# A change to a kernel

A Trainium2 kernel in raw Bass. Each change is traced through the code before it is run; then its result is given, and at the end why.

## The inputs

From the reference program:

~~~python
kernel_name = 'mk_dlrm_tower_d1_rec_r8_57a5f0'
~~~

The reference program's inputs, by name, type and shape:

~~~text
dense_ctx: float32 [1024, 16]
ids: int32 [1024, 16]
tbl_0: float32 [1250, 256]
tbl_1: float32 [1250, 256]
tbl_2: float32 [1250, 256]
tbl_3: float32 [12500, 256]
tbl_4: float32 [12500, 256]
tbl_5: float32 [1000, 256]
tbl_6: float32 [12500, 256]
tbl_7: float32 [1250, 256]
tbl_8: float32 [12500, 256]
tbl_9: float32 [12500, 256]
tbl_10: float32 [1250, 256]
tbl_11: float32 [1250, 256]
tbl_12: float32 [12500, 256]
tbl_13: float32 [1250, 256]
tbl_14: float32 [12500, 256]
tbl_15: float32 [1250, 256]
W_top1: float32 [64, 512]
b_top1: float32 [512]
W_top2: float32 [512, 256]
b_top2: float32 [256]
W_top3: float32 [256, 1]
L0_rec_Ws: float32 [3, 16, 256]
L0_rec_bs: float32 [3, 16]
~~~

## The kernel

This version passes the check below.

~~~python
import concourse.bass as bass
from concourse import mybir
from contextlib import ExitStack
def dlrm_tower(nc, dense_ctx, ids, tables, W_top1, b_top1, W_top2, b_top2, W_top3, layer_W, layer_b, out):
    fp32 = mybir.dt.float32
    i32 = mybir.dt.int32
    ALU = mybir.AluOpType
    ACT = mybir.ActivationFunctionType
    AX = mybir.AxisListType
    B, F = ids.shape
    L, O, E = layer_W.shape
    T = B // 128
    H = E // 128
    HB = H * 128
    D = dense_ctx.shape[1]
    C1 = W_top1.shape[1] // 128
    C2 = W_top2.shape[1] // 128
    KIN = L * O + D
    G8 = 128 // O
    NP = F // 2
    POOL_ROWS = [(0, 1, 15), (4, 5, 11), (12, 13, 3), (13, 14, 2), (14, 15, 1)]
    VEC_FIELDS = [11, 10, 9, 8, 7, 6, 5, 3, 2, 1]
    QUAD = 4
    RING_1 = 44
    RING = 44
    vec_segments = []
    at = 0
    for f in VEC_FIELDS:
        g, left = f + 1, F - 1 - f
        while left:
            n = min(left, RING_1 - at) if at < RING_1 else left
            vec_segments.append((f, g, n, at if at < RING_1 else at - RING_1, at))
            g, left, at = g + n, left - n, at + n
    VEC_PAIRS = at
    POOL_PAIRS = sum(n for _, _, n in POOL_ROWS)
    assert VEC_PAIRS + POOL_PAIRS == F * (F - 1) // 2 and VEC_PAIRS - RING_1 == RING
    NV = len(vec_segments)
    NPOOL = len(POOL_ROWS)
    VQ, PQ = VEC_PAIRS // QUAD, POOL_PAIRS // QUAD
    DIAG, V0, PROJ, P0, V1, P1, V2, V3, V4, V5 = range(10)
    USES = 10
    SETS = {DIAG: [("d", q) for q in range(4)], V0: [("v", q) for q in range(0, 4)],
            P0: [("p", q) for q in range(0, 4)], V1: [("v", q) for q in range(4, 8)],
            P1: [("p", q) for q in range(4, PQ)], V2: [("v", q) for q in range(8, 12)],
            V3: [("v", q) for q in range(12, 16)], V4: [("v", q) for q in range(16, 20)],
            V5: [("v", q) for q in range(20, VQ)]}
    ORDER = sorted(SETS)
    NS = len(ORDER)
    RELUED = 5
    SQUARES = 2
    FPS = F // SQUARES
    OPERANDS = [5, 4, 3, 2, 1, 0]
    NOP = len(OPERANDS)
    def set_pairs(u):
        return QUAD * len(SETS[u]) // 4
    def last_segment(f_list):
        return max(i for i, s in enumerate(vec_segments) if s[0] in f_list)
    freed_after = [last_segment([f for f in VEC_FIELDS if f // 2 == n]) + 1 for n in OPERANDS]
    def segments_before_quad(q):
        need = QUAD * (q + 1)
        return min(i for i, s in enumerate(vec_segments) if s[4] + s[2] >= need) + 1
    def pool_rows_before_quad(q):
        total = 0
        for i, (_, _, n) in enumerate(POOL_ROWS):
            total += n
            if total >= QUAD * (q + 1):
                return i + 1
    def ring_guard(seg):
        _, _, n, slot, number = seg
        first_turn = number < RING_1
        readers = []
        for u, quads in SETS.items():
            for kind, q in quads:
                if kind != "v":
                    continue
                for s in range(QUAD * q, QUAD * q + QUAD):
                    turn1 = s < RING_1
                    if turn1 != first_turn and slot <= (s if turn1 else s - RING_1) < slot + n:
                        readers.append(u)
        return (1 if first_turn else 0), max(readers) if readers else None
    CH = 4
    OC = O // CH
    def count(per_tile, t, n):
        return per_tile * (t + 2) + n
    ctx = ExitStack()
    with ctx:
        def sb(name, shape, dt=fp32):
            return ctx.enter_context(nc.sbuf_tensor(name, shape, dt))
        def ps(name, shape):
            return ctx.enter_context(nc.psum_tensor(name, shape, fp32))
        def sem(name):
            return ctx.enter_context(nc.semaphore(name))
        ids_sb = sb("ids_sb", [128, 2, F], i32)
        X = [sb(f"X{p}", [128, F, E]) for p in range(2)]
        XT = [sb(f"XT{p}", [128, F, HB]) for p in range(2)]
        vec_pairs = sb("vec_pairs", [128, RING, HB])
        pool_pairs = sb("pool_pairs", [128, POOL_PAIRS, HB])
        squares = sb("squares", [128, F, HB])
        relued = sb("relued", [128, RELUED, 512])
        partial = sb("partial", [128, 4, 128])
        proj = sb("proj", [128, 4, 128])
        cross = sb("cross", [128, O, F * F])
        mlp_in = [sb(f"mlp_in{p}", [128, KIN]) for p in range(2)]
        mlp_inT = sb("mlp_inT", [KIN, 128])
        hidden1 = sb("hidden1", [128, C1, 128])
        hidden2 = sb("hidden2", [128, C2, 128])
        tick_word = sb("tick_word", [1, 1])
        y_row = sb("y_row", [1, 2, 128])
        ident = sb("ident", [128, 128])
        pick_in_32 = sb("pick_in_32", [128, 32])
        spread32 = sb("spread32", [O, 4, 32])
        layer_rows = sb("layer_rows", [L * O, E])
        bias_in = sb("bias_in", [O, 1])
        WT = sb("WT", [128, H, 64])
        bias0 = sb("bias0", [128, 2])
        bias12 = sb("bias12", [128, 2 * O])
        w1 = sb("w1", [KIN, C1, 128])
        w2 = sb("w2", [128, C1, C2 * 128])
        w3 = sb("w3", [128, C2])
        b1 = sb("b1", [128, C1])
        b2 = sb("b2", [128, C2])
        turn_bank = ps("turn_bank", [128, 512])
        operand_bank = [ps(f"operand_bank{i}", [128, 512]) for i in range(2)]
        work_bank = [ps(f"work_bank{i}", [128, 512]) for i in range(2)]
        sum_bank = ps("sum_bank", [128, 512])
        proj_bank = ps("proj_bank", [128, 512])
        misc_bank = ps("misc_bank", [128, 512])
        z0_ps = misc_bank[:, 0:O]
        mlp_inT_ps = misc_bank[0:KIN, 128:256]
        ids_in = [sem(f"ids_in{p}") for p in range(2)]
        dense_in = [sem(f"dense_in{p}") for p in range(2)]
        y_out = [sem(f"y_out{p}") for p in range(2)]
        gathered = [sem(f"gathered{f}") for f in range(F)]
        weights_in = sem("weights_in")
        mlp_weights_in = sem("mlp_weights_in")
        tick = sem("tick")
        const_pool = sem("const_pool")
        const_vec = sem("const_vec")
        setup_vec = sem("setup_vec")
        setup_pe = sem("setup_pe")
        setup_act = sem("setup_act")
        turned = sem("turned")
        xt_ready = sem("xt_ready")
        operand_ready = sem("operand_ready")
        vec_done = sem("vec_done")
        pool_done = sem("pool_done")
        squared = sem("squared")
        work_filled = sem("work_filled")
        work_drained = sem("work_drained")
        set_summed = sem("set_summed")
        sums_copied = sem("sums_copied")
        z0_ready = sem("z0_ready")
        z0_kept = sem("z0_kept")
        proj_ready = sem("proj_ready")
        crossed = sem("crossed")
        cross_summed = sem("cross_summed")
        mlp_pe = sem("mlp_pe")
        mlp_act = sem("mlp_act")
        MA = C1 + C2 + 2
        block = ctx.enter_context(nc.Block())
        def steps(step):
            step(0, 0, 0, True, True, False)
            with nc_loop[0](0, (T - 2) // 2) as i:
                step(2 * i + 1, 1, i, True, True, True)
                step(2 * i + 2, 0, i, True, True, True)
            step(T - 1, 1, (T - 2) // 2, True, False, True)
            step(T, 0, (T - 2) // 2, False, False, True)
        nc_loop = [None]
        @block.sync
        def _(sp):
            def fetch_ids(t, p, first):
                if not first:
                    sp.wait_ge(turned, NP * (t - 1))
                sp.dma_start(ids_sb[:, p, :], ids[bass.ds(t * 128, 128), :]).then_inc(ids_in[p], 16)
            def fetch_dense(t, p, first):
                if not first:
                    sp.wait_ge(mlp_pe, count(4, t - 2, 1))
                sp.dma_start(mlp_in[p][:, L * O:KIN],
                             dense_ctx[bass.ds(t * 128, 128), :]).then_inc(dense_in[p], 16)
            fetch_ids(0, 0, True)
            fetch_ids(1, 1, True)
            sp.dma_start(layer_rows[:, :], layer_W.rearrange("l o e -> (l o) e")).then_inc(weights_in, 16)
            sp.dma_start(bias12[:, :], layer_b.rearrange("l o -> (l o)")[None, O:L * O]
                         .to_broadcast([128, 2 * O])).then_inc(weights_in, 16)
            with nc.allow_non_contiguous_dma(reason="16 biases, once"):
                sp.dma_start(bias_in[:, :], layer_b[0:1, :].rearrange("l o -> o l")).then_inc(weights_in, 16)
            fetch_dense(0, 0, True)
            fetch_dense(1, 1, True)
            sp.dma_start(w1[:, :, :], W_top1.rearrange("k (c n) -> k c n", n=128)).then_inc(mlp_weights_in, 16)
            sp.dma_start(w2[:, :, :], W_top2.rearrange("(c k) n -> k c n", k=128)).then_inc(mlp_weights_in, 16)
            with nc.allow_non_contiguous_dma(reason="768 biases and 256 weights, once"):
                sp.dma_start(w3[:, :], W_top3.rearrange("(c k) o -> k (c o)", k=128)).then_inc(mlp_weights_in, 16)
                sp.dma_start(b1[:, :], b_top1.rearrange("(c k) -> k c", k=128)).then_inc(mlp_weights_in, 16)
                sp.dma_start(b2[:, :], b_top2.rearrange("(c k) -> k c", k=128)).then_inc(mlp_weights_in, 16)
            fetch_ids(2, 0, False)
            fetch_ids(3, 1, False)
            with sp.Fori(0, (T - 4) // 2) as i:
                fetch_dense(2 * i + 2, 0, False)
                fetch_ids(2 * i + 4, 0, False)
                fetch_dense(2 * i + 3, 1, False)
                fetch_ids(2 * i + 5, 1, False)
            fetch_dense(T - 2, 0, False)
            fetch_dense(T - 1, 1, False)
        @block.gpsimd
        def _(pool):
            def take_waits(n):
                pool.wait_ge(const_pool, 2)
                if not (isinstance(n, int) and n == 0):
                    pool.wait_ge(tick, n)
                pool.tensor_tensor(tick_word[:, :], ident[0:1, 0:1], ident[0:1, 0:1], ALU.mult).then_inc(tick, 1)
            def gathers(t, p, k):
                first = isinstance(k, int) and k == 0
                pool.wait_ge(ids_in[p], 16 * (k + 1))
                if not first:
                    for f in range(F):
                        pool.wait_ge(gathered[f], 16 * t)
                    pool.wait_ge(turned, NP * (t - 1))
                    pool.wait_ge(operand_ready, NOP * (t - 2) + OPERANDS.index(F // 4) + 1)
                    take_waits(2 * (t - 2))
                elif t == 1:
                    for f in range(F):
                        pool.wait_ge(gathered[f], 16)
                for f in reversed(range(F)):
                    if f == F // 2 - 1 and not first:
                        pool.wait_ge(operand_ready, NOP * (t - 1))
                        take_waits(2 * (t - 2) + 1)
                    pool.indirect_dma_start(
                        X[p][:, f, :], None, tables[f][:, :],
                        bass.IndirectOffsetOnAxis(ap=ids_sb[:, p, f:f + 1], axis=0)).then_inc(gathered[f], 16)
            def pairs(t, p):
                at = 0
                pool.wait_ge(xt_ready, NP * (t + 1))
                if not (isinstance(t, int) and t == 0):
                    pool.wait_ge(work_filled, USES * t)
                for f, g, n in POOL_ROWS:
                    pool.tensor_tensor(pool_pairs[:, at:at + n, :],
                                       XT[p][:, f:f + 1, :].to_broadcast([128, n, HB]),
                                       XT[p][:, g:g + n, :], ALU.mult).then_inc(pool_done, 1)
                    at += n
            pool.memset(ident[:, :], 0.0).then_inc(const_pool, 1)
            gathers(0, 0, 0)
            pool.wait_ge(const_pool, 1)
            pool.affine_select(out=ident[:, :], in_=ident[:, :], compare_op=ALU.not_equal, fill=1.0,
                               base=0, pattern=[[-1, 128]], channel_multiplier=1).then_inc(const_pool, 1)
            gathers(1, 1, 0)
            pairs(0, 0)
            with pool.Fori(0, (T - 2) // 2) as i:
                gathers(2 * i + 2, 0, i + 1)
                pairs(2 * i + 1, 1)
                gathers(2 * i + 3, 1, i + 1)
                pairs(2 * i + 2, 0)
            pairs(T - 1, 1)
        @block.scalar
        def _(act):
            def turn_copy(t, p, n, first=False):
                m = NP - 1 - n
                act.wait_ge(turned, NP * t + m + 1)
                if m == 0 and not first:
                    act.wait_ge(vec_done, NV * (t - 1))
                    act.wait_ge(pool_done, NPOOL * (t - 1))
                    act.wait_ge(squared, SQUARES * (t - 1))
                    act.wait_ge(work_filled, USES * (t - 2) + PROJ + 1)
                act.activation(XT[p][:, 2 * n:2 * n + 2, :], turn_bank[:, :], ACT.Copy).then_inc(xt_ready, 1)
            def square(t, p, i, first):
                if i == 0:
                    act.wait_ge(xt_ready, NP * (t + 1))
                    if not first:
                        act.wait_ge(work_filled, USES * (t - 1) + DIAG + 1)
                act.activation(squares[:, i * FPS:(i + 1) * FPS, :], XT[p][:, i * FPS:(i + 1) * FPS, :],
                               ACT.Square).then_inc(squared, 1)
            def relu_set(t, u, first):
                s = ORDER.index(u)
                act.wait_ge(work_filled, USES * t + u + 1)
                if s >= RELUED:
                    act.wait_ge(set_summed, NS * t + s - RELUED + 1)
                elif not first:
                    act.wait_ge(set_summed, NS * t)
                cols = 128 * set_pairs(u)
                twice = u != DIAG
                act.activation(relued[:, s % RELUED, 0:cols], work_bank[u % 2][:, 0:cols], ACT.Relu,
                               bias=bias0[:, 1:2] if twice else bias0[:, 0:1],
                               scale=2.0 if twice else 1.0).then_inc(work_drained, 1)
            def copy_sums(t):
                act.wait_ge(set_summed, NS * (t + 1))
                act.activation(partial[:, :, :], sum_bank[:, :], ACT.Copy).then_inc(sums_copied, 1)
            def copy_proj(t, first):
                act.wait_ge(work_filled, USES * t + PROJ + 1)
                if not first:
                    act.wait_ge(proj_ready, t)
                act.activation(proj[:, :, :], work_bank[PROJ % 2][:, :], ACT.Copy).then_inc(work_drained, 1)
            def sum_cross(t, p, l, c):
                act.wait_ge(crossed, count(2 * CH, t, CH * l + c + 1))
                for o in range(OC * c, OC * c + OC):
                    last = act.activation(cross[:, o, :], cross[:, o, :], ACT.Relu,
                                          bias=bias12[:, O * l + o:O * l + o + 1],
                                          accum_out=mlp_in[p][:, O * (l + 1) + o:O * (l + 1) + o + 1])
                last.then_inc(cross_summed, 1)
            def mlp(t, p, k, part):
                act.wait_ge(mlp_pe, count(4, t, part + 1))
                if part == 0:
                    act.activation(mlp_inT[:, :], mlp_inT_ps, ACT.Copy).then_inc(mlp_act, 1)
                elif part == 1:
                    for c in range(C1):
                        act.activation(hidden1[:, c, :], turn_bank[:, c * 128:(c + 1) * 128], ACT.Relu,
                                       bias=b1[:, c:c + 1]).then_inc(mlp_act, 1)
                elif part == 2:
                    for c in range(C2):
                        act.activation(hidden2[:, c, :], turn_bank[:, c * 128:(c + 1) * 128], ACT.Relu,
                                       bias=b2[:, c:c + 1]).then_inc(mlp_act, 1)
                else:
                    act.wait_ge(y_out[p], 16 * (k + 1))
                    act.activation(y_row[0:1, p, :], turn_bank[0:1, 256:384], ACT.Copy).then_inc(mlp_act, 1)
                    act.wait_ge(mlp_act, count(MA, t, MA))
                    act.dma_start(out[bass.ds(t * 128, 128), :].rearrange("b o -> o b"),
                                  y_row[0:1, p, :]).then_inc(y_out[p], 16)
            def step(t, p, k, front, fetch, back):
                first = isinstance(t, int) and t == 0
                q = 1 - p
                if back:
                    copy_sums(t - 1)
                if front:
                    relu_set(t, DIAG, first)
                if back:
                    sum_cross(t - 1, q, 0, 0)
                    sum_cross(t - 1, q, 0, 1)
                if front:
                    relu_set(t, V0, first)
                if back:
                    sum_cross(t - 1, q, 0, 2)
                    sum_cross(t - 1, q, 0, 3)
                if fetch:
                    turn_copy(t + 1, q, 7, first)
                    turn_copy(t + 1, q, 6)
                if front:
                    copy_proj(t, first)
                if fetch:
                    turn_copy(t + 1, q, 5)
                if front:
                    relu_set(t, P0, first)
                    relu_set(t, V1, first)
                if fetch:
                    turn_copy(t + 1, q, 4)
                if front:
                    relu_set(t, P1, first)
                    relu_set(t, V2, first)
                if back:
                    sum_cross(t - 1, q, 1, 0)
                    sum_cross(t - 1, q, 1, 1)
                if fetch:
                    turn_copy(t + 1, q, 3)
                    turn_copy(t + 1, q, 2)
                if back:
                    sum_cross(t - 1, q, 1, 2)
                    sum_cross(t - 1, q, 1, 3)
                if fetch:
                    turn_copy(t + 1, q, 1)
                    turn_copy(t + 1, q, 0)
                if back:
                    mlp(t - 1, q, k, 0)
                    mlp(t - 1, q, k, 1)
                if fetch:
                    square(t + 1, q, 0, False)
                if back:
                    mlp(t - 1, q, k, 2)
                if front:
                    relu_set(t, V3, first)
                if fetch:
                    square(t + 1, q, 1, False)
                if back:
                    mlp(t - 1, q, k, 3)
                if front:
                    relu_set(t, V4, first)
                    relu_set(t, V5, first)
            act.wait_ge(setup_pe, 1)
            act.wait_ge(const_vec, 1)
            for h in range(H):
                act.activation(WT[:, h, 0:O], work_bank[0][:, 48 * h:48 * h + O], ACT.Copy).then_inc(setup_act, 1)
                act.activation(WT[:, h, 2 * O:4 * O], work_bank[0][:, 48 * h + O:48 * h + 3 * O],
                               ACT.Copy).then_inc(setup_act, 1)
            for i in range(2):
                act.activation(bias0[:, i:i + 1], work_bank[0][:, 128:129], ACT.Copy,
                               scale=1.0 + i).then_inc(setup_act, 1)
            act.wait_ge(setup_act, 6)
            act.wait_ge(mlp_weights_in, 80)
            act.nop().then_inc(cross_summed, 2 * 2 * CH)
            act.nop().then_inc(mlp_act, 2 * MA)
            for p in range(2):
                act.nop().then_inc(y_out[p], 16)
            for n in reversed(range(NP)):
                turn_copy(0, 0, n, True)
            for i in range(SQUARES):
                square(0, 0, i, True)
            nc_loop[0] = act.Fori
            steps(step)
            for p in range(2):
                act.wait_ge(y_out[p], 16 * (T // 2 + 1))
        @block.tensor
        def _(pe):
            def turn(t, p, n, first=False):
                m = NP - 1 - n
                for f in (2 * n + 1, 2 * n):
                    pe.wait_ge(gathered[f], 16 * (t + 1))
                if not (first and m == 0):
                    pe.wait_ge(xt_ready, NP * t + m)
                if m == 0 and not first:
                    pe.wait_ge(mlp_act, count(MA, t - 3, MA))
                for i in range(2):
                    for h in range(H):
                        last = pe.transpose(turn_bank[:, 256 * i + 128 * h:256 * i + 128 * h + 128],
                                            X[p][:, 2 * n + i, 128 * h:128 * h + 128], ident[:, :])
                last.then_inc(turned, 1)
            def operand(t, p, m, first=False):
                n = OPERANDS[m]
                if m >= 2:
                    pe.wait_ge(vec_done, NV * t + freed_after[m - 2])
                elif not first:
                    pe.wait_ge(vec_done, NV * (t - 1) + freed_after[NOP - 2 + m])
                for f in (2 * n, 2 * n + 1):
                    pe.wait_ge(gathered[f], 16 * (t + 1))
                for i in range(2):
                    for h in range(H):
                        last = pe.transpose(
                            operand_bank[m % 2][:, 256 * i + 128 * h:256 * i + 128 * h + 128],
                            X[p][:, 2 * n + i, 128 * h:128 * h + 128], ident[:, :])
                last.then_inc(operand_ready, 1)
            def wait_work_bank(t, u, first):
                if not (first and u < 2):
                    pe.wait_ge(work_drained, USES * t + u - 1)
            def contract(t, u, first):
                wait_work_bank(t, u, first)
                for kind in ("v", "p", "d"):
                    quads = [q for k, q in SETS[u] if k == kind]
                    if quads and kind == "v":
                        pe.wait_ge(vec_done, NV * t + segments_before_quad(quads[-1]))
                    elif quads and kind == "p":
                        pe.wait_ge(pool_done, NPOOL * t + pool_rows_before_quad(quads[-1]))
                    elif quads:
                        pe.wait_ge(squared, SQUARES * (t + 1))
                for h in range(H):
                    n = set_pairs(u)
                    for j in range(4):
                        kind, q = SETS[u][n * j // QUAD]
                        slot = QUAD * q + n * j % QUAD
                        if kind == "v" and slot >= RING_1:
                            slot -= RING_1
                        src = {"v": vec_pairs, "p": pool_pairs, "d": squares}[kind]
                        last = pe.matmul(work_bank[u % 2][32 * j:32 * j + 32, 0:128 * n], WT[:, h, 0:32],
                                         src[:, slot:slot + n, 128 * h:128 * h + 128],
                                         start=(h == 0), stop=(h == H - 1))
                last.then_inc(work_filled, 1)
            def add_sets(t, uses, first):
                s = ORDER.index(uses[-1])
                pe.wait_ge(work_drained, USES * t + uses[-1] + 1)
                if uses[0] == ORDER[0] and not first:
                    pe.wait_ge(sums_copied, t)
                for u in uses:
                    s = ORDER.index(u)
                    j = s % 4
                    cols = 128 * set_pairs(u)
                    pe.matmul(sum_bank[32 * j:32 * j + 32, 0:cols], pick_in_32[:, :], relued[:, s % RELUED, 0:cols],
                              start=(s < 4), stop=(s + 4 >= NS)).then_inc(set_summed, 1)
            def project(t, p, first):
                wait_work_bank(t, PROJ, first)
                for h in range(H):
                    for j in range(4):
                        last = pe.matmul(work_bank[PROJ % 2][32 * j:32 * j + 32, :], WT[:, h, 32:64],
                                         XT[p][:, 4 * j:4 * j + 4, 128 * h:128 * h + 128],
                                         start=(h == 0), stop=(h == H - 1))
                last.then_inc(work_filled, 1)
            def turn_proj(t):
                pe.wait_ge(work_drained, USES * t + PROJ + 1)
                pe.wait_ge(crossed, count(2 * CH, t - 1, 2 * CH))
                for i in range(4):
                    last = pe.transpose(proj_bank[:, 128 * i:128 * i + 128], proj[:, i, :], ident[:, :])
                last.then_inc(proj_ready, 1)
            def finish_z0(t):
                pe.wait_ge(sums_copied, t + 1)
                pe.wait_ge(z0_kept, count(1, t - 1, 1))
                for k in range(4):
                    last = pe.matmul(z0_ps, partial[:, k, :], pick_in_32[:, 0:O], start=(k == 0), stop=(k == 3))
                last.then_inc(z0_ready, 1)
            def mlp(t, p, k, part):
                if part == 0:
                    pe.wait_ge(cross_summed, count(2 * CH, t, 2 * CH))
                    pe.wait_ge(z0_kept, count(1, t, 1))
                    pe.wait_ge(dense_in[p], 16 * (k + 1))
                    pe.matmul(mlp_inT_ps, mlp_in[p][:, :], ident[:, :], start=True, stop=True).then_inc(mlp_pe, 1)
                elif part == 1:
                    pe.wait_ge(mlp_act, count(MA, t, 1))
                    pe.wait_ge(xt_ready, NP * T if isinstance(t, int) and t >= T - 2 else NP * (t + 3))
                    for c in range(C1):
                        last = pe.matmul(turn_bank[:, c * 128:(c + 1) * 128], w1[:, c, :], mlp_inT[:, :],
                                         start=True, stop=True)
                    last.then_inc(mlp_pe, 1)
                elif part == 2:
                    pe.wait_ge(mlp_act, count(MA, t, 1 + C1))
                    for m in range(C2):
                        for c in range(C1):
                            last = pe.matmul(turn_bank[:, m * 128:(m + 1) * 128], w2[:, c, m * 128:(m + 1) * 128],
                                             hidden1[:, c, :], start=(c == 0), stop=(c == C1 - 1))
                    last.then_inc(mlp_pe, 1)
                else:
                    pe.wait_ge(mlp_act, count(MA, t, 1 + C1 + C2))
                    for m in range(C2):
                        last = pe.matmul(turn_bank[0:1, 256:384], w3[:, m:m + 1], hidden2[:, m, :],
                                         start=(m == 0), stop=(m == C2 - 1))
                    last.then_inc(mlp_pe, 1)
            def step(t, p, k, front, fetch, back):
                first = isinstance(t, int) and t == 0
                q = 1 - p
                if back:
                    finish_z0(t - 1)
                if front and not first:
                    operand(t, p, 2)
                if front:
                    contract(t, DIAG, first)
                    contract(t, V0, first)
                if front and not first:
                    operand(t, p, 3)
                if fetch:
                    turn(t + 1, q, 7)
                if front:
                    project(t, p, first)
                if fetch:
                    turn(t + 1, q, 6)
                    turn(t + 1, q, 5)
                if front:
                    operand(t, p, 4)
                    contract(t, P0, first)
                    contract(t, V1, first)
                if fetch:
                    turn(t + 1, q, 4)
                if front:
                    add_sets(t, (DIAG, V0, P0, V1), first)
                    contract(t, P1, first)
                    operand(t, p, 5)
                    contract(t, V2, first)
                if fetch:
                    turn(t + 1, q, 3)
                    turn(t + 1, q, 2)
                if front:
                    turn_proj(t)
                if fetch:
                    turn(t + 1, q, 1)
                    turn(t + 1, q, 0)
                if back:
                    mlp(t - 1, q, k, 0)
                    mlp(t - 1, q, k, 1)
                if fetch:
                    operand(t + 1, q, 0)
                if back:
                    mlp(t - 1, q, k, 2)
                if front:
                    contract(t, V3, first)
                if back:
                    mlp(t - 1, q, k, 3)
                if front:
                    contract(t, V4, first)
                if fetch:
                    operand(t + 1, q, 1)
                if front:
                    contract(t, V5, first)
                    add_sets(t, (P1, V2, V3, V4), first)
                    add_sets(t, (V5,), first)
            pe.wait_ge(const_pool, 2)
            pe.wait_ge(const_vec, 1)
            pe.wait_ge(weights_in, 48)
            for h in range(H):
                pe.transpose(work_bank[0][:, 48 * h:48 * h + 48], layer_rows[:, 128 * h:128 * h + 128],
                             ident[0:L * O, 0:L * O])
            pe.matmul(work_bank[0][:, 128:129], spread32[:, :, :], bias_in[:, :], start=True,
                      stop=True).then_inc(setup_pe, 1)
            pe.nop().then_inc(mlp_pe, 2 * 4)
            pe.wait_ge(setup_act, 6)
            for n in reversed(range(NP)):
                turn(0, 0, n, True)
                if n in OPERANDS[0:4]:
                    operand(0, 0, OPERANDS.index(n), True)
            pe.wait_ge(mlp_weights_in, 80)
            nc_loop[0] = pe.Fori
            steps(step)
        @block.vector
        def _(vec):
            def segments(t, p, fields, first):
                for i, seg in enumerate(vec_segments):
                    f, g, n, slot, _ = seg
                    if f not in fields:
                        continue
                    m = OPERANDS.index(f // 2)
                    vec.wait_ge(operand_ready, NOP * t + m + 1)
                    vec.wait_ge(xt_ready, NP * t + NP - (g // 2))
                    back, use = ring_guard(seg)
                    if use is not None and not (first and back):
                        vec.wait_ge(work_filled, USES * (t - back) + use + 1)
                    col = 256 * (f % 2)
                    vec.tensor_tensor(vec_pairs[:, slot:slot + n, :],
                                      operand_bank[m % 2][:, None, col:col + HB].to_broadcast([128, n, HB]),
                                      XT[p][:, g:g + n, :], ALU.mult).then_inc(vec_done, 1)
            def keep_z0(t, p):
                vec.wait_ge(z0_ready, t + 1)
                vec.wait_ge(mlp_pe, count(4, t - 2, 1))
                vec.tensor_copy(mlp_in[p][:, 0:O], z0_ps).then_inc(z0_kept, 1)
            def cross_products(t, p, l):
                if l == 0:
                    vec.wait_ge(z0_kept, count(1, t, 1))
                    vec.wait_ge(proj_ready, t + 1)
                    vec.wait_ge(cross_summed, count(2 * CH, t - 1, 2 * CH))
                else:
                    vec.wait_ge(cross_summed, count(2 * CH, t, CH))
                z = mlp_in[p][:, None, O * l:O * l + O, None].to_broadcast([128, OC, O, F])
                P = proj_bank[:, :].rearrange("p (x l o) -> p l o x", l=2, o=O)
                for c in range(CH):
                    vec.tensor_tensor(cross[:, OC * c:OC * c + OC, :].rearrange("p o (g x) -> p o g x", x=F),
                                      z, P[:, l, OC * c:OC * c + OC, None, :].to_broadcast([128, OC, O, F]),
                                      ALU.mult).then_inc(crossed, 1)
            def step(t, p, k, front, fetch, back):
                first = isinstance(t, int) and t == 0
                if front:
                    segments(t, p, (11, 10, 9, 8), first)
                if back:
                    keep_z0(t - 1, 1 - p)
                    cross_products(t - 1, 1 - p, 0)
                if front:
                    segments(t, p, (7, 6, 5), first)
                if back:
                    cross_products(t - 1, 1 - p, 1)
                if front:
                    segments(t, p, (3, 2, 1), first)
            vec.memset(WT[:, :, :], 0.0).then_inc(setup_vec, 1)
            vec.wait_ge(const_pool, 2)
            vec.tensor_reduce(pick_in_32[:, :], ident[:, :].rearrange("p (j c) -> p c j", c=32),
                              AX.X, ALU.add).then_inc(setup_vec, 1)
            vec.tensor_copy(spread32[:, :, :], ident[0:O, None, 0:32].to_broadcast([O, 4, 32])).then_inc(setup_vec, 1)
            vec.wait_ge(setup_vec, 3)
            vec.nop().then_inc(const_vec, 1)
            vec.nop().then_inc(z0_kept, 2)
            vec.nop().then_inc(crossed, 2 * 2 * CH)
            nc_loop[0] = vec.Fori
            steps(step)
_TABLES = [f"tbl_{f}" for f in range(16)]
_INS = ["dense_ctx", "ids"] + _TABLES + ["W_top1", "b_top1", "W_top2", "b_top2", "W_top3", "L0_rec_Ws", "L0_rec_bs"]
_OUTS = [((1024, 1), "float32")]
def kernel(**inputs):
    import numpy as _np
    import concourse.bacc as _bacc
    from concourse import mybir as _mybir
    from concourse.bass_utils import run_bass_kernel_spmd as _run
    nc = _bacc.Bacc("TRN2", target_bir_lowering=False, num_devices=1)
    arrays, args = {}, {}
    for name in _INS:
        a = _np.ascontiguousarray(inputs[name])
        arrays[f"in_{name}"] = a
        args[name] = nc.dram_tensor(f"in_{name}", a.shape, _mybir.dt.from_np(a.dtype), kind="ExternalInput").ap()
    shape, dtype = _OUTS[0]
    y = nc.dram_tensor("out_y", shape, _mybir.dt.from_np(_np.dtype(dtype)), kind="ExternalOutput").ap()
    dlrm_tower(nc, args["dense_ctx"], args["ids"], [args[n] for n in _TABLES], args["W_top1"], args["b_top1"],
               args["W_top2"], args["b_top2"], args["W_top3"], args["L0_rec_Ws"], args["L0_rec_bs"], y)
    r = _run(nc, [arrays], core_ids=[0])
    return r.results[0]["out_y"]
~~~

## The check

Each version is built for the chip and then run in the instruction-level simulator with its race detector on. The run must end, and the outputs must be finite and agree with the reference within bounds. A version can fail by a data race, a semaphore race, a deadlock, NaN or inf, wrong values, a read of memory that it has not written, or a refusal by the build. The simulator fills memory that was never written with NaN and refuses most reads of bytes that still belong to an earlier tile. The race detector takes semaphore waits and drains, with what follows from them, as order. Queue order serves between TensorE's matmuls and transposes, except in the row-tile case below; on another engine it does not order a compute instruction's write after an earlier compute instruction's read, whatever the distance. It also counts as data races, when nothing orders them, two engines on one PSUM bank and 32-partition quadrant, reads included; two matmuls from different row tiles of one tiling mode into one bank and quadrant; and two Pool instructions in which different Q7 cores both read or both write the same 16 partitions, the cores being counted from each operand's start partition. A wait on an engine's compute instruction covers its earlier compute instructions. Most reads of SBUF or PSUM bytes last written under another tensor's name are refused, padding included.

## Change 1, to the kernel above

~~~diff
--- before.py
+++ after.py
@@ -37,7 +37,7 @@
     NV = len(vec_segments)
     NPOOL = len(POOL_ROWS)
     VQ, PQ = VEC_PAIRS // QUAD, POOL_PAIRS // QUAD
-    DIAG, V0, PROJ, P0, V1, P1, V2, V3, V4, V5 = range(10)
+    V0, PROJ, V1, P0, DIAG, P1, V2, V3, V4, V5 = range(10)
     USES = 10
     SETS = {DIAG: [("d", q) for q in range(4)], V0: [("v", q) for q in range(0, 4)],
             P0: [("p", q) for q in range(0, 4)], V1: [("v", q) for q in range(4, 8)],
@@ -46,7 +46,7 @@
             V5: [("v", q) for q in range(20, VQ)]}
     ORDER = sorted(SETS)
     NS = len(ORDER)
-    RELUED = 5
+    RELUED = 8
     SQUARES = 2
     FPS = F // SQUARES
     OPERANDS = [5, 4, 3, 2, 1, 0]
@@ -119,14 +119,13 @@
         w3 = sb("w3", [128, C2])
         b1 = sb("b1", [128, C1])
         b2 = sb("b2", [128, C2])
-        turn_bank = ps("turn_bank", [128, 512])
+        turn_bank = [ps(f"turn_bank{i}", [128, 512]) for i in range(2)]
         operand_bank = [ps(f"operand_bank{i}", [128, 512]) for i in range(2)]
         work_bank = [ps(f"work_bank{i}", [128, 512]) for i in range(2)]
         sum_bank = ps("sum_bank", [128, 512])
         proj_bank = ps("proj_bank", [128, 512])
-        misc_bank = ps("misc_bank", [128, 512])
-        z0_ps = misc_bank[:, 0:O]
-        mlp_inT_ps = misc_bank[0:KIN, 128:256]
+        z0_ps = sum_bank[:, 0:O]
+        mlp_inT_ps = sum_bank[0:KIN, 128:256]
         ids_in = [sem(f"ids_in{p}") for p in range(2)]
         dense_in = [sem(f"dense_in{p}") for p in range(2)]
         y_out = [sem(f"y_out{p}") for p in range(2)]
@@ -260,7 +259,7 @@
                     act.wait_ge(pool_done, NPOOL * (t - 1))
                     act.wait_ge(squared, SQUARES * (t - 1))
                     act.wait_ge(work_filled, USES * (t - 2) + PROJ + 1)
-                act.activation(XT[p][:, 2 * n:2 * n + 2, :], turn_bank[:, :], ACT.Copy).then_inc(xt_ready, 1)
+                act.activation(XT[p][:, 2 * n:2 * n + 2, :], turn_bank[m % 2][:, :], ACT.Copy).then_inc(xt_ready, 1)
             def square(t, p, i, first):
                 if i == 0:
                     act.wait_ge(xt_ready, NP * (t + 1))
@@ -301,15 +300,15 @@
                     act.activation(mlp_inT[:, :], mlp_inT_ps, ACT.Copy).then_inc(mlp_act, 1)
                 elif part == 1:
                     for c in range(C1):
-                        act.activation(hidden1[:, c, :], turn_bank[:, c * 128:(c + 1) * 128], ACT.Relu,
+                        act.activation(hidden1[:, c, :], turn_bank[0][:, c * 128:(c + 1) * 128], ACT.Relu,
                                        bias=b1[:, c:c + 1]).then_inc(mlp_act, 1)
                 elif part == 2:
                     for c in range(C2):
-                        act.activation(hidden2[:, c, :], turn_bank[:, c * 128:(c + 1) * 128], ACT.Relu,
+                        act.activation(hidden2[:, c, :], turn_bank[1][:, c * 128:(c + 1) * 128], ACT.Relu,
                                        bias=b2[:, c:c + 1]).then_inc(mlp_act, 1)
                 else:
                     act.wait_ge(y_out[p], 16 * (k + 1))
-                    act.activation(y_row[0:1, p, :], turn_bank[0:1, 256:384], ACT.Copy).then_inc(mlp_act, 1)
+                    act.activation(y_row[0:1, p, :], turn_bank[1][0:1, 256:384], ACT.Copy).then_inc(mlp_act, 1)
                     act.wait_ge(mlp_act, count(MA, t, MA))
                     act.dma_start(out[bass.ds(t * 128, 128), :].rearrange("b o -> o b"),
                                   y_row[0:1, p, :]).then_inc(y_out[p], 16)
@@ -319,53 +318,43 @@
                 if back:
                     copy_sums(t - 1)
                 if front:
-                    relu_set(t, DIAG, first)
+                    square(t, p, 0, first)
                 if back:
                     sum_cross(t - 1, q, 0, 0)
                     sum_cross(t - 1, q, 0, 1)
                 if front:
                     relu_set(t, V0, first)
+                if fetch:
+                    turn_copy(t + 1, q, 7, first)
                 if back:
                     sum_cross(t - 1, q, 0, 2)
+                if fetch:
+                    turn_copy(t + 1, q, 6)
+                if back:
                     sum_cross(t - 1, q, 0, 3)
-                if fetch:
-                    turn_copy(t + 1, q, 7, first)
-                    turn_copy(t + 1, q, 6)
                 if front:
                     copy_proj(t, first)
                 if fetch:
                     turn_copy(t + 1, q, 5)
-                if front:
+                    turn_copy(t + 1, q, 4)
+                if front:
+                    square(t, p, 1, first)
+                    relu_set(t, V1, first)
                     relu_set(t, P0, first)
-                    relu_set(t, V1, first)
-                if fetch:
-                    turn_copy(t + 1, q, 4)
-                if front:
+                    relu_set(t, DIAG, first)
                     relu_set(t, P1, first)
                     relu_set(t, V2, first)
-                if back:
-                    sum_cross(t - 1, q, 1, 0)
-                    sum_cross(t - 1, q, 1, 1)
-                if fetch:
-                    turn_copy(t + 1, q, 3)
-                    turn_copy(t + 1, q, 2)
-                if back:
-                    sum_cross(t - 1, q, 1, 2)
-                    sum_cross(t - 1, q, 1, 3)
-                if fetch:
-                    turn_copy(t + 1, q, 1)
-                    turn_copy(t + 1, q, 0)
+                for c, n in enumerate((3, 2, 1, 0)):
+                    if back:
+                        sum_cross(t - 1, q, 1, c)
+                    if fetch:
+                        turn_copy(t + 1, q, n)
                 if back:
                     mlp(t - 1, q, k, 0)
                     mlp(t - 1, q, k, 1)
-                if fetch:
-                    square(t + 1, q, 0, False)
-                if back:
                     mlp(t - 1, q, k, 2)
                 if front:
                     relu_set(t, V3, first)
-                if fetch:
-                    square(t + 1, q, 1, False)
                 if back:
                     mlp(t - 1, q, k, 3)
                 if front:
@@ -388,8 +377,6 @@
                 act.nop().then_inc(y_out[p], 16)
             for n in reversed(range(NP)):
                 turn_copy(0, 0, n, True)
-            for i in range(SQUARES):
-                square(0, 0, i, True)
             nc_loop[0] = act.Fori
             steps(step)
             for p in range(2):
@@ -400,13 +387,13 @@
                 m = NP - 1 - n
                 for f in (2 * n + 1, 2 * n):
                     pe.wait_ge(gathered[f], 16 * (t + 1))
-                if not (first and m == 0):
-                    pe.wait_ge(xt_ready, NP * t + m)
+                if not (first and m < 2):
+                    pe.wait_ge(xt_ready, NP * t + m - 1)
                 if m == 0 and not first:
                     pe.wait_ge(mlp_act, count(MA, t - 3, MA))
                 for i in range(2):
                     for h in range(H):
-                        last = pe.transpose(turn_bank[:, 256 * i + 128 * h:256 * i + 128 * h + 128],
+                        last = pe.transpose(turn_bank[m % 2][:, 256 * i + 128 * h:256 * i + 128 * h + 128],
                                             X[p][:, 2 * n + i, 128 * h:128 * h + 128], ident[:, :])
                 last.then_inc(turned, 1)
             def operand(t, p, m, first=False):
@@ -452,7 +439,7 @@
                 s = ORDER.index(uses[-1])
                 pe.wait_ge(work_drained, USES * t + uses[-1] + 1)
                 if uses[0] == ORDER[0] and not first:
-                    pe.wait_ge(sums_copied, t)
+                    pe.wait_ge(mlp_act, count(MA, t - 1, 1))
                 for u in uses:
                     s = ORDER.index(u)
                     j = s % 4
@@ -489,20 +476,20 @@
                     pe.wait_ge(mlp_act, count(MA, t, 1))
                     pe.wait_ge(xt_ready, NP * T if isinstance(t, int) and t >= T - 2 else NP * (t + 3))
                     for c in range(C1):
-                        last = pe.matmul(turn_bank[:, c * 128:(c + 1) * 128], w1[:, c, :], mlp_inT[:, :],
+                        last = pe.matmul(turn_bank[0][:, c * 128:(c + 1) * 128], w1[:, c, :], mlp_inT[:, :],
                                          start=True, stop=True)
                     last.then_inc(mlp_pe, 1)
                 elif part == 2:
                     pe.wait_ge(mlp_act, count(MA, t, 1 + C1))
                     for m in range(C2):
                         for c in range(C1):
-                            last = pe.matmul(turn_bank[:, m * 128:(m + 1) * 128], w2[:, c, m * 128:(m + 1) * 128],
+                            last = pe.matmul(turn_bank[1][:, m * 128:(m + 1) * 128], w2[:, c, m * 128:(m + 1) * 128],
                                              hidden1[:, c, :], start=(c == 0), stop=(c == C1 - 1))
                     last.then_inc(mlp_pe, 1)
                 else:
                     pe.wait_ge(mlp_act, count(MA, t, 1 + C1 + C2))
                     for m in range(C2):
-                        last = pe.matmul(turn_bank[0:1, 256:384], w3[:, m:m + 1], hidden2[:, m, :],
+                        last = pe.matmul(turn_bank[1][0:1, 256:384], w3[:, m:m + 1], hidden2[:, m, :],
                                          start=(m == 0), stop=(m == C2 - 1))
                     last.then_inc(mlp_pe, 1)
             def step(t, p, k, front, fetch, back):
@@ -513,7 +500,6 @@
                 if front and not first:
                     operand(t, p, 2)
                 if front:
-                    contract(t, DIAG, first)
                     contract(t, V0, first)
                 if front and not first:
                     operand(t, p, 3)
@@ -524,23 +510,21 @@
                 if fetch:
                     turn(t + 1, q, 6)
                     turn(t + 1, q, 5)
-                if front:
+                    turn(t + 1, q, 4)
+                if front:
+                    contract(t, V1, first)
                     operand(t, p, 4)
                     contract(t, P0, first)
-                    contract(t, V1, first)
-                if fetch:
-                    turn(t + 1, q, 4)
-                if front:
-                    add_sets(t, (DIAG, V0, P0, V1), first)
+                    contract(t, DIAG, first)
                     contract(t, P1, first)
+                    contract(t, V2, first)
+                if fetch:
+                    turn(t + 1, q, 3)
+                if front:
                     operand(t, p, 5)
-                    contract(t, V2, first)
-                if fetch:
-                    turn(t + 1, q, 3)
+                    turn_proj(t)
+                if fetch:
                     turn(t + 1, q, 2)
-                if front:
-                    turn_proj(t)
-                if fetch:
                     turn(t + 1, q, 1)
                     turn(t + 1, q, 0)
                 if back:
@@ -552,6 +536,7 @@
                     mlp(t - 1, q, k, 2)
                 if front:
                     contract(t, V3, first)
+                    add_sets(t, (V0, V1, P0, DIAG), first)
                 if back:
                     mlp(t - 1, q, k, 3)
                 if front:
~~~

### Trace

1. The diff, hunk by hunk.
- Use numbers: V0=0, PROJ=1, V1=2, P0=3, DIAG=4, P1=5, V2..V5=6..9.
- `RELUED` goes from 5 to 8, so `relued` gets 8 slots.
- `turn_bank` becomes two PSUM tensors. `misc_bank` goes, and `z0_ps` and `mlp_inT_ps` move into `sum_bank`.
- `turn_copy` reads `turn_bank[m % 2]`. MLP part 1 uses bank 0, parts 2 and 3 use bank 1.
- ACT `step`: squares of tile t now run in step t, and copies and cross sums are interleaved. The prologue squares are dropped.
- `turn` waits `NP * t + m - 1`, skipped for `first and m < 2`.
- `add_sets` waits `mlp_act` instead of `sums_copied`.
- PE `step` is reordered, and the first `add_sets` comes after V3 with sets (V0, V1, P0, DIAG).

2. Space. PSUM holds turn 2 + operand 2 + work 2 + sum 1 + proj 1 = 8 banks. For SBUF, `turn_copy` moves 512 columns into two fields, so HB=256 and H=2. The 768 biases and 256 weights give C1=4, C2=2. Bytes per partition: ids 128, X 32768, XT 32768, vec_pairs 45056, pool_pairs 32768, squares 16384, relued 16384, partial and proj 4096, cross 16384. That makes 196736. mlp_in is at most 1024 (KIN ≤ 128). mlp_inT 512, hidden 3072, tick 4, y_row 1024, ident 512, pick 128, spread 512, layer_rows 1024, bias_in 4, WT 512, bias0 and bias12 136, w1 2048, w2 4096, w3/b1/b2 32. The total is 211376. The Trainium skill's SBUF page puts the usable space at about 208 KiB, 212992 bytes. About 1.6 KB stays free, enough for small padding.

3. Do the use numbers match the issue order? PE issues V0, project, V1, P0, DIAG, P1, V2, V3, V4, V5, that is 0..9. ACT drains V0, copy_proj, V1, P0, DIAG, P1, V2, V3, V4, V5, the same. Both counters therefore mean what `USES * t + u + 1` says, and `u % 2` picks the same bank on both engines.

4. Sum positions: s is V0 0, V1 1, P0 2, DIAG 3, P1 4, V2 5, V3 6, V4 7, V5 8. PE adds in exactly that order. Quadrants 0..3 each start with a full 512-column set (`start=(s < 4)`). V5 has s=8, quadrant 0, 256 columns, stop. The zero region is bank × quadrant, so one quadrant's start leaves the others alone.

5. `relued` reuse. Only V5 has s ≥ 8; it waits `set_summed` ≥ 9t+1, which is the V0 add reading slot 0. PE issues that add after V3, ahead of V5, so it arrives. Slots 0..7 wait 9t, the end of the previous tile.

6. Can `turn` overwrite a bank before its copy? Turn m needs the copy of m-2, whose count is 8t+m-1: equal. For m=0 the earlier user is m=6 of the previous tile, count 8t-1. For m=1 it is m=7, count 8t. In the prologue m=0 and 1 find fresh banks, and m=2 waits for 1. MLP readers: m=0 waits `count(MA, t - 3, MA)` = MA·t, which with the 2·MA preload is the end of tile t-3's MLP. PE reaches m=1 later, so both banks are covered.

7. MLP into the turn banks: part 1 of tile t waits 8(t+3), all copies of the tile turned in that step (step 6: mlp(5), 64). At t ≥ T-2 it is 8T. Part 2 writes bank 1 after part 1's wait; part 3 waits for 1+C1+C2, after both hidden2 reads. Neither bank has an unordered reader.

8. `sum_bank` now has six kinds of access. `copy_sums(t-1)` waits 9t sums. `finish_z0` waits `sums_copied`. `keep_z0` waits `z0_ready`. MLP part 0 waits `z0_kept` = t'+3 for its tile t'; the preload of 2 makes this the read of that same tile. ACT copies mlp_inT after `mlp_pe`. The next `add_sets` waits `mlp_act` ≥ MA(t+1)+1, that copy; at t=1 this is 2·MA+1, past the preload. At t=0 nothing has used the bank. The dropped `sums_copied` wait is implied, since `finish_z0(t-1)` took it earlier on PE. Does z0's start hurt the sums? They have already been copied, and the next four starts clear each quadrant again.

9. `partial`: `copy_sums(t)` rewrites it after 9(t+1) sums, issued on PE behind the `finish_z0(t-1)` that read it. That order holds.

10. Squares. In step t `square(t, p, 0, first)` waits `xt_ready` 8(t+1), finished in step t-1, or in the prologue at t=0. It waits `work_filled` 10(t-1)+5, the last DIAG read. PE's DIAG waits `squared` ≥ 2(t+1), and both squares stand before relu V1 on ACT. Is XT overwritten too early? `turn_copy(t+1)` at m=0 waits `squared` ≥ 2t, the tile t-1 squares that used XT[q]. The other XT readers are covered by vec_done 11t, pool_done 5t and `work_filled` 10(t-1)+2, the projection.

11. The vector ring: ends are 4, 9, 15, 22, 30, 39, 44, 49, 61, 74, 88, giving NV=11. Second-turn segments wait on V0, V1, V1, V2, whose uses 0, 2, 2, 6 are filled before. First-turn segments wait on V2..V5 of t-1. `max(readers)` still means the last one completed.

12. Deadlock, middle step, PE against the others:
- `operand` 2 needs vec_done +2, V0 +4, `operand` 3 +4: fields 11..8 come first on the vector engine.
- Turn 5 (m=2) needs copy 7, turn 4 (m=3) copy 6. ACT reaches them after sum_cross (0,1) and (0,2), fed by `finish_z0` at the step's start.
- V1 needs +6 and drain of V0. `operand` 4 needs +6. P0 needs the projection drained. DIAG needs V1 drained, P1 needs P0, V2 needs DIAG and +8; field 5 uses operand 3, already issued.
- Turn 3 needs copy 5, `operand` 5 needs +8. `turn_proj` needs the second-layer products, which need only sum_cross (0,3). Turns 2, 1, 0 need copies 4, 3, 2; ACT's copy 3 follows sum_cross (1,0), copy 2 follows (1,1).
- MLP part 0 needs sum_cross (1,3), after copy 1, whose turn is issued. `operand(t+1, 0)` needs +10, with operand 4 and V1 present.
- V3 needs P1 drained and +10. `add_sets` needs DIAG drained and the mlp_inT copy. MLP part 3 needs hidden2. V4 needs V2 drained, the next operand +11, V5 needs V3 drained.

No edge points to a later instruction in a cycle.

13. Step 0 has no back part, and the mlp_act and crossed preloads serve its waits. Step T-1 has no fetch. Step T runs back work only. Pool gathers of t+1 ask for all turns and operands of t-1, finished in step t-1; `pairs(t)` asks for `work_filled` 10t. Both are met.

14. Weighing: no step left a fault. The riskiest new access is the set sum into `sum_bank` over z0 and mlp_inT, closed by `pe.wait_ge(mlp_act, count(MA, t - 1, 1))` together with the `z0_kept` wait. The SBUF margin is the second risk. The forecast is a pass.

Verdict before the run: it passes the check (chance of passing: 88 in 100).

### Result

The version failed with a data race.

~~~text
RaceCondition: Single-core race (core 0)
WRITE(XT0) without proper synchronization with prior op READ(XT0) which is PE instruction #64, but this WRITE is only synchronized with PE instructions through #51.
Prior Instruction I-1185 :  PE Matmult out=[dt.float32@work_bank1_set:[[512, 32], [1, 512]]] in=[dt.float32@XT0_set:[[4096, 128], [256, 4], [1, 128]], dt.float32@WT_set+32:[[128, 128], [1, 32]]] start_tensor_calc=True stop_tensor_calc=False tile_size=(128, 32) tile_position=(0, 0) 
Current Instruction I-511 : ACT Activation wait:S[turned]>=8 out=[dt.float32@XT0_set:[[4096, 128], [1, 512]]] in=[dt.float32@turn_bank1_set:[[512, 128], [1, 512]], 0, 1, 0] func=ActivationFunctionType.Copy  update:S[xt_ready]++1
~~~

## Trying a fix

The write is the prologue copy `turn_copy(0, 0, 0, True)`: `turned` 8 gives t=0, m=7, bank 1, XT0's first 512 columns. The prior read is PE's `project(0)`: h=0, j=0, fields 0 to 3, `work_bank1`. PE therefore read XT0 before the copy filled it. `project` has no `xt_ready` wait. It used to inherit one: `contract(t, DIAG, first)` stood ahead and waited for both squares, hence all eight copies. Moving DIAG behind it is the fault. V0 needs only fields 11 to 8's products, `xt_ready` 4; the last prologue turn waits only for 6. At t=1, the turn ahead waits for 15, also short of 16. `project` itself must wait for `NP * (t + 1)`; this keeps the new order and two turn banks.

~~~diff
--- before.py
+++ after.py
@@ -449,4 +449,5 @@
             def project(t, p, first):
                 wait_work_bank(t, PROJ, first)
+                pe.wait_ge(xt_ready, NP * (t + 1))
                 for h in range(H):
                     for j in range(4):
~~~

Tile t's eight copies stand in ACT's prologue or in step t-1, and their turns precede `project(t)` on PE, so the wait can be met without a cycle. It orders the projection's reads after every copy. The other XT readers, squares, vector segments and Pool pairs, carry their own `xt_ready` waits. No space or count changes. The remaining risk is a second fault in the moved banks or sums; the recount found none. Chance of passing: 90 in 100.

The patched version passed the check.

The run confirms that the patch cures the fault; it was not run on a chip. The moved squares and two turn banks stay. Only tile 0's projection gains an order, and PE gives up starting it before the last copy. At t=1 the turn's 15 is short of 16, but there `finish_z0(0)` waits for `sums_copied`, behind tile 1's eight copies on ACT, so that projection was already ordered. "Moving DIAG behind it is the fault" names one lost guard of three.

## Why change 1 failed

Three guards held back tile 0's projection in the passing kernel, and any one was enough. One was the `squared` wait of `contract(t, DIAG, first)`. Another was the wait of `turn(1, 1, 7)`, `NP * t + m`, which is 8. The third was in `project` itself: with PROJ = 2, `wait_work_bank` asked for `work_drained` ≥ 1, the DIAG relu, which stands behind the eight prologue copies on ACT. The change moved the first behind the projection, lowered the second to 8 + 0 - 1 = 7, and made PROJ 1, so that `if not (first and u < 2)` skips the third. That 7, not the prologue's 6, is the nearest bound before the read, one copy short.

The deciding rule is the check's: a read is ordered after another engine's write only by waits, drains and what follows from them. The Trainium skill's overview page says that the engines run in parallel and synchronize only through semaphores, so a chip could project from fields 0 and 1 before they are filled (not run).

The trace in hindsight. Step 10 asked "Is XT overwritten too early?" and listed the projection among the readers of the earlier tile, but did not ask whether `project` starts after its own tile is written. Its "finished in step t-1, or in the prologue" describes ACT's order, which PE does not share.

Step 6 recounted `NP * t + m - 1` for reuse of the turn banks alone. The old value had also guarded `project` in step 0. Step 3 rightly matched the use numbers with the issue order and the banks, but did not ask which waits `first and u < 2` skips after the renumbering. Step 12 walked a middle step and named the projection as something that P0 waits for, without its own need of XT. What the `squared` wait had ordered for later PE instructions was not asked, so step 14's "no step left a fault" is false.

Walking step 0 by hand gives 4 from V0 and 7 from the turn, against the needed 8.

To carry over. When a block is moved later on its engine, a wait is lowered for double buffering, or a use is renumbered, list every later instruction that relied on the changed wait for its own operands. Recount those in each kind of step, the first included, where no back part supplies another order.
